# Rescheduling of the self-attention tail: one output projection moved to another PSUM bank, with the order of tensor-engine work and the waits around the last two tiles changed

A Trainium2 kernel in raw Bass, reviewed for correctness before it was run.

## The reference

~~~python
import numpy as np
import jax
import jax.numpy as jnp
def _softmax(x, axis=-1):
    return jax.nn.softmax(x, axis=axis)
def _gelu(x):
    return jax.nn.gelu(x, approximate=True)
def _silu(x):
    return jax.nn.silu(x)
def _sigmoid(x):
    return jax.nn.sigmoid(x)
def _layernorm(x, axis=-1, eps=1e-05):
    m = jnp.mean(x, axis=axis, keepdims=True)
    v = jnp.var(x, axis=axis, keepdims=True)
    return (x - m) / jnp.sqrt(v + eps)
def _scatter_add(tgt, idx, src, axis=0):
    return tgt.at[idx].add(src)
def _segment_sum(src, seg, n):
    return jax.ops.segment_sum(src, seg, n)
kernel_name = 'mk_perceiver_d1_seqx_r8_f3dbed'
def setup_inputs(seed: int=0):
    np.random.seed(seed)
    _w = jnp.asarray
    def _rec_inputs():
        import jax
        import jax.numpy as jnp
        _rk = jax.random.key(seed)
        x = -0.0003929 + 0.9999 * jax.random.normal(jax.random.fold_in(_rk, 1), (16, 64, 256), jnp.float32)
        _lenS = 64 - jax.random.randint(jax.random.fold_in(_rk, 7), (16,), 0, max(1, 64 // 4) + 1, jnp.int32)
        _lenS2 = 1601 - jax.random.randint(jax.random.fold_in(_rk, 8), (16,), 0, max(1, 1601 // 4) + 1, jnp.int32)
        _ctx_2048P = jax.random.normal(jax.random.fold_in(_rk, 11), (16, 16, 256), jnp.float32)
        _ctx_2048c = jax.random.dirichlet(jax.random.fold_in(_rk, 511), 0.3 * jnp.ones((16,), jnp.float32), (16, 1601))
        _ctx_2048t = jnp.einsum('bsk,bkd->bsd', _ctx_2048c, _ctx_2048P)
        _ctx_2048t = _ctx_2048t * jax.lax.rsqrt(jnp.mean(jnp.square(_ctx_2048t)) + 1e-12) * 0.953939
        ctx_2048 = -1.39393e-06 + 0.999914 * (_ctx_2048t + 0.3 * jax.random.normal(jax.random.fold_in(_rk, 611), (16, 1601, 256), jnp.float32))
        itok_BxS_0_1023 = jax.random.randint(jax.random.fold_in(_rk, 12), (16, 64), 0, 128, jnp.int32)
        return (x, ctx_2048, itok_BxS_0_1023)
    x, ctx_2048, itok_BxS_0_1023 = _rec_inputs()
    def _L0_xattn_setup():
        import jax, jax.numpy as jnp
        import numpy as np
        B, Lq, Lk = (2, 512, 128)
        Q_DIM, KV_DIM = (256, 256)
        H, HD = (16, 128)
        KVC, QC, R = (64, 96, 64)
        LOOKBACK = 8
        NEG = -1e+30
        def _rope(x, L):
            half = x.shape[-1] // 2
            inv_freq = 1.0 / 10000.0 ** (jnp.arange(half, dtype=jnp.float32) / half)
            ang = jnp.arange(L, dtype=jnp.float32)[:, None] * inv_freq
            cos, sin = (jnp.cos(ang), jnp.sin(ang))
            x1, x2 = (x[..., :half], x[..., half:])
            return jnp.concatenate([x1 * cos - x2 * sin, x1 * sin + x2 * cos], axis=-1)
        key = jax.random.key(seed)
        ks = jax.random.split(key, 11)
        def w(k, shape, fan_in):
            return jax.random.normal(k, shape, jnp.float32) / np.sqrt(fan_in).astype(np.float32)
        return {'q': jax.random.normal(ks[0], (B, Lq, Q_DIM), jnp.float32), 'kv': jax.random.normal(ks[1], (B, Lk, KV_DIM), jnp.float32), 'seg_id': jnp.sort(jax.random.randint(ks[2], (B, Lq), 0, Lk), axis=-1), 'W_kvc': w(ks[3], (KV_DIM, KVC), KV_DIM), 'W_dq': w(ks[4], (Q_DIM, QC), Q_DIM), 'W_uq': w(ks[5], (QC, H * HD), QC), 'W_qr': w(ks[6], (QC, H * R), QC), 'W_uk': w(ks[7], (KVC, H * HD), KVC), 'W_kr': w(ks[8], (KVC, R), KVC), 'W_uv': w(ks[9], (KVC, H * HD), KVC), 'W_o': w(ks[10], (H * HD, Q_DIM), H * HD)}
    _L0_xattn_all = _L0_xattn_setup()
    _L0_xattn_in = {k: v for k, v in _L0_xattn_all.items() if k in ('W_kvc', 'W_dq', 'W_uq', 'W_qr', 'W_uk', 'W_kr', 'W_uv', 'W_o')}
    del _L0_xattn_all
    def _L0_attn_setup():
        import jax, jax.numpy as jnp
        import numpy as np
        HEADS = 16
        key = jax.random.key(seed)
        ks = jax.random.split(key, 5)
        B, T, D = (2, 256, 256)
        s = 0.02
        return {'x': jax.random.normal(ks[0], (B, T, D), dtype=jnp.float32), 'Wq': jax.random.normal(ks[1], (D, D), dtype=jnp.float32) * s, 'Wk': jax.random.normal(ks[2], (D, D), dtype=jnp.float32) * s, 'Wv': jax.random.normal(ks[3], (D, D), dtype=jnp.float32) * s, 'Wo': jax.random.normal(ks[4], (D, D), dtype=jnp.float32) * s}
    _L0_attn_all = _L0_attn_setup()
    _L0_attn_in = {k: v for k, v in _L0_attn_all.items() if k in ('Wq', 'Wk', 'Wv', 'Wo')}
    del _L0_attn_all
    def _L0_ffn_setup():
        import jax, jax.numpy as jnp
        import numpy as np
        E, TOPK, H, I, NSH = (8, 2, 256, 640, 2)
        B, S = (2, 128)
        key = jax.random.key(seed)
        ks = jax.random.split(key, 8)
        sc = 0.02
        return {'x': jax.random.normal(ks[0], (B, S, H), dtype=jnp.float32), 'w_router': jax.random.normal(ks[1], (E, H), dtype=jnp.float32), 'wg': jax.random.normal(ks[2], (E, I, H), dtype=jnp.float32) * sc, 'wu': jax.random.normal(ks[3], (E, I, H), dtype=jnp.float32) * sc, 'wd': jax.random.normal(ks[4], (E, H, I), dtype=jnp.float32) * sc, 'sg': jax.random.normal(ks[5], (NSH, I, H), dtype=jnp.float32) * sc, 'su': jax.random.normal(ks[6], (NSH, I, H), dtype=jnp.float32) * sc, 'sd': jax.random.normal(ks[7], (NSH, H, I), dtype=jnp.float32) * sc}
    _L0_ffn_all = _L0_ffn_setup()
    _L0_ffn_in = {k: v for k, v in _L0_ffn_all.items() if k in ('w_router', 'wg', 'wu', 'wd', 'sg', 'su', 'sd')}
    del _L0_ffn_all
    return {'x': x, 'ctx_2048': ctx_2048, 'itok_BxS_0_1023': itok_BxS_0_1023, 'L0_xattn_W_kvc': _L0_xattn_in['W_kvc'], 'L0_xattn_W_dq': _L0_xattn_in['W_dq'], 'L0_xattn_W_uq': _L0_xattn_in['W_uq'], 'L0_xattn_W_qr': _L0_xattn_in['W_qr'], 'L0_xattn_W_uk': _L0_xattn_in['W_uk'], 'L0_xattn_W_kr': _L0_xattn_in['W_kr'], 'L0_xattn_W_uv': _L0_xattn_in['W_uv'], 'L0_xattn_W_o': _L0_xattn_in['W_o'], 'L0_attn_Wq': _L0_attn_in['Wq'], 'L0_attn_Wk': _L0_attn_in['Wk'], 'L0_attn_Wv': _L0_attn_in['Wv'], 'L0_attn_Wo': _L0_attn_in['Wo'], 'L0_ffn_w_router': _L0_ffn_in['w_router'], 'L0_ffn_wg': _L0_ffn_in['wg'], 'L0_ffn_wu': _L0_ffn_in['wu'], 'L0_ffn_wd': _L0_ffn_in['wd'], 'L0_ffn_sg': _L0_ffn_in['sg'], 'L0_ffn_su': _L0_ffn_in['su'], 'L0_ffn_sd': _L0_ffn_in['sd']}
def reference(x, ctx_2048, itok_BxS_0_1023, L0_xattn_W_kvc, L0_xattn_W_dq, L0_xattn_W_uq, L0_xattn_W_qr, L0_xattn_W_uk, L0_xattn_W_kr, L0_xattn_W_uv, L0_xattn_W_o, L0_attn_Wq, L0_attn_Wk, L0_attn_Wv, L0_attn_Wo, L0_ffn_w_router, L0_ffn_wg, L0_ffn_wu, L0_ffn_wd, L0_ffn_sg, L0_ffn_su, L0_ffn_sd):
    import jax
    import jax.numpy as jnp
    def _L0_xattn_ref(q, kv, seg_id, W_kvc, W_dq, W_uq, W_qr, W_uk, W_kr, W_uv, W_o):
        import jax, jax.numpy as jnp
        import numpy as np
        B, Lq, Lk = (2, 512, 128)
        Q_DIM, KV_DIM = (256, 256)
        H, HD = (16, 128)
        KVC, QC, R = (64, 96, 64)
        LOOKBACK = 8
        NEG = -1e+30
        def _rope(x, L):
            half = x.shape[-1] // 2
            inv_freq = 1.0 / 10000.0 ** (jnp.arange(half, dtype=jnp.float32) / half)
            ang = jnp.arange(L, dtype=jnp.float32)[:, None] * inv_freq
            cos, sin = (jnp.cos(ang), jnp.sin(ang))
            x1, x2 = (x[..., :half], x[..., half:])
            return jnp.concatenate([x1 * cos - x2 * sin, x1 * sin + x2 * cos], axis=-1)
        b, lq, _ = q.shape
        lk = kv.shape[1]
        kv_c = kv @ W_kvc
        q_c = q @ W_dq
        q_nope = (q_c @ W_uq).reshape(b, lq, H, HD).transpose(0, 2, 1, 3)
        q_rope = (q_c @ W_qr).reshape(b, lq, H, R).transpose(0, 2, 1, 3)
        k_nope = (kv_c @ W_uk).reshape(b, lk, H, HD)
        v = (kv_c @ W_uv).reshape(b, lk, H, HD)
        k_rope = kv_c @ W_kr
        q_rope = _rope(q_rope, lq)
        k_rope = _rope(k_rope, lk)
        scale = 1.0 / np.sqrt(HD + R).astype(np.float32)
        scores = (jnp.einsum('bhqd,bkhd->bhqk', q_nope, k_nope) + jnp.einsum('bhqr,bkr->bhqk', q_rope, k_rope)) * scale
        k_ids = jnp.arange(lk)[None, None, :]
        qs = seg_id[:, :, None]
        good = (k_ids <= qs) & (k_ids >= qs - LOOKBACK)
        scores = jnp.where(good[:, None, :, :], scores, NEG)
        attn = jax.nn.softmax(scores, axis=-1)
        out = jnp.einsum('bhqk,bkhd->bqhd', attn, v).reshape(b, lq, H * HD)
        return out @ W_o
    def _L0_attn_ref(x, Wq, Wk, Wv, Wo):
        import jax, jax.numpy as jnp
        import numpy as np
        HEADS = 16
        B, T, _ = x.shape
        H = HEADS
        Dh = Wq.shape[1] // H
        q = (x @ Wq).reshape(B, T, H, Dh)
        k = (x @ Wk).reshape(B, T, H, Dh)
        v = (x @ Wv).reshape(B, T, H, Dh)
        scores = jnp.einsum('bthd,bshd->bhts', q, k)
        mask = jnp.tril(jnp.ones((T, T), dtype=scores.dtype))
        scores = scores * mask
        attn = jax.nn.softmax(scores / T ** 0.5, axis=-1)
        out = jnp.einsum('bhts,bshd->bthd', attn, v).reshape(B, T, H * Dh)
        return out @ Wo
    def _L0_ffn_ref(x, w_router, wg, wu, wd, sg, su, sd):
        import jax, jax.numpy as jnp
        import numpy as np
        E, TOPK, H, I, NSH = (8, 2, 256, 640, 2)
        B, S = (2, 128)
        b, s, h = x.shape
        xt = x.reshape(-1, h)
        T = xt.shape[0]
        logits = jnp.einsum('th,eh->te', xt.astype(jnp.float32), w_router.astype(jnp.float32))
        scores = jax.nn.sigmoid(logits)
        topk_w, topk_i = jax.lax.top_k(scores, TOPK)
        topk_w = topk_w / jnp.sum(topk_w, axis=-1, keepdims=True)
        comb = jnp.zeros((T, E), dtype=xt.dtype)
        comb = comb.at[jnp.arange(T)[:, None], topk_i].add(topk_w.astype(xt.dtype))
        gate = jax.nn.silu(jnp.einsum('th,eih->tei', xt, wg))
        up = jnp.einsum('th,eih->tei', xt, wu)
        expert_out = jnp.einsum('tei,ehi->teh', gate * up, wd)
        out = jnp.einsum('te,teh->th', comb, expert_out)
        sgate = jax.nn.silu(jnp.einsum('th,jih->tji', xt, sg))
        sup = jnp.einsum('th,jih->tji', xt, su)
        out = out + jnp.einsum('tji,jhi->th', sgate * sup, sd)
        return out.reshape(b, s, h)
    x = x + _L0_xattn_ref(_layernorm(x, axis=-1), ctx_2048, itok_BxS_0_1023, L0_xattn_W_kvc, L0_xattn_W_dq, L0_xattn_W_uq, L0_xattn_W_qr, L0_xattn_W_uk, L0_xattn_W_kr, L0_xattn_W_uv, L0_xattn_W_o)
    x = x + _L0_attn_ref(_layernorm(x, axis=-1), L0_attn_Wq, L0_attn_Wk, L0_attn_Wv, L0_attn_Wo)
    x = x + _L0_ffn_ref(_layernorm(x, axis=-1), L0_ffn_w_router, L0_ffn_wg, L0_ffn_wu, L0_ffn_wd, L0_ffn_sg, L0_ffn_su, L0_ffn_sd)
    return x
_drawn_inputs = setup_inputs
def setup_inputs(seed=0):
    import zlib
    import numpy as np
    out = dict(_drawn_inputs(seed))
    spreads = {}
    factors = {'L0_attn_Wq': 8.0,
     'L0_attn_Wk': 8.0,
     'L0_ffn_w_router': 4.164,
     'L0_ffn_wg': 3.617,
     'L0_ffn_wu': 3.596,
     'L0_ffn_wd': 3.584}
    for name, (base, spread) in spreads.items():
        noise = np.random.default_rng([zlib.crc32(name.encode()), seed]).standard_normal(out[name].shape)
        drawn = base * np.exp(spread * noise) if base else spread * noise
        out[name] = jnp.asarray(drawn.astype(out[name].dtype))
    for name, factor in factors.items():
        out[name] = (out[name] * factor).astype(out[name].dtype)
    return out
~~~

## The kernel before

This version passed the check below.

Parts that the change does not touch are left out, as marked.

~~~python
from contextlib import ExitStack
import numpy as np
import concourse.bass as bass
from concourse import mybir
F32 = mybir.dt.float32
BF16 = mybir.dt.bfloat16
I32 = mybir.dt.int32
U32 = mybir.dt.uint32
ALU = mybir.AluOpType
ACT = mybir.ActivationFunctionType
AX = mybir.AxisListType
P = 128
B, LQ, D = 16, 64, 256
LK = 1601
T = B * LQ
NT = T // P
KT = D // P
TB = P // LQ
H, HD, KVC, QC, R = 16, 128, 64, 96, 64
NP_ = H // 2
LOOKBACK = 8
NEG = -1e30
XSCALE = float(1.0 / np.sqrt(np.float32(HD + R)))
EPS = 1e-5
DH = D // H
SSCALE = 1.0 / LQ ** 0.5
E, TOPK, I, NSH = 8, 2, 640, 2
IC = I // P
CA = 3 * P
WX = KT * 2 * I + IC * D
UR = P // 2
NU = -(-((T * TOPK + E * (UR - 1)) // UR) // 2)
STEPS = T // UR
GU = KT * 2 * I
ZC = 16
PAIRS = [(j, i) for j in range(NSH) for i in range(0, NT, 2)]
GF = NT // 2 + 1
MF = GF * IC
MN = len(PAIRS) * IC
UP_BANK = [(0, 1, 3, 2)[m % 4] for m in range(MF)] + [(7, 0, 2)[m % 3] for m in range(MN - MF)]
CT_BANK = (3, 3, 6, 7)
Y_BANK = [(5, 5), (4, 4), (5, 5), (4, 4), (5, 5), (1, 1), (3, 3), (4, 5)]
WARM_UP = 9
CHUNKS = -(-LK // P)
LAST = LK - P
SEEN = (CHUNKS - 1) * P - LAST
HEAD = {"reload": 32, "stats": 3, "power": 1, "norm": 1, "xT": 1, "xT_out": 1, "qc": 1, "qc_out": 1,
        "y": 1, "y_out": 1, "rotate": 2, "qT": 1, "qT_out": 1}
CHUNK = {"ctx": 64, "window": 4, "kv": 1, "kv_out": 1, "krotate": 2, "kT": 1, "kT_out": 1}
# ... lines 50 to 52 left out
TAIL = {"divide": 2, "uT": 1, "uT_out": 1, "project": 1, "join": 4, "power2": 1, "keep": 1}
FIRST = {"fold": 1, "fold_out": 1}
CLEAR = {"clear": 1}
HEAD_STEPS, CHUNK_STEPS, TAIL_STEPS = (sum(x.values()) for x in (HEAD, CHUNK, TAIL))
TILE_STEPS = HEAD_STEPS + CHUNKS * CHUNK_STEPS + TAIL_STEPS
FIRST_STEPS = sum(FIRST.values())
ALL_STEPS = FIRST_STEPS + NT * TILE_STEPS + sum(CLEAR.values())
PACK_A = {"ident": P, "rope_c": 2 * R, "rope_s": 2 * R, "sel": TB * P // 2, "keypos": P}
PACK_B = {"tril": LQ, "hmask": 4, "w_router": KT * E, "ones": P, "before": P, "rank": E, "upto": E * E, "steps_of": STEPS,
# ... lines 62 to 65 left out
def build(nc, dram):
    with ExitStack() as ctx:
        def sb(name, shape, dt=F32):
            return ctx.enter_context(nc.sbuf_tensor(name, shape, dt))
        def sem(name):
            return ctx.enter_context(nc.semaphore(name))
        ps = ctx.enter_context(nc.psum_tensor("ps", [P, 8, 512], F32))
# ... lines 73 to 138 left out
        QT = cut(TB, H, LQ)
# ... lines 140 to 143 left out
        PT = cut(TB, NP_, P)
        rec = sb("rec", [P, TB, NP_])
        Un = cut(TB, NP_, KVC)
        UT = cut(NP_ // 2, 2, P)
# ... lines 148 to 154 left out
        OT = ctxT[:, 1].rearrange("p h (b q) -> p h b q", b=TB)
# ... lines 156 to 227 left out
        S = {n: sem(n) for n in names}
# ... lines 229 to 236 left out
        OC = TB * (2 * DH + 1)
# ... lines 238 to 256 left out
        def chunks(eng, do):
            with eng.Fori(0, CHUNKS - 1) as c:
                do(c, False)
            do(CHUNKS - 1, True)
        def general(eng, tile, first=None, clear=None):
            eng.wait_ge(far_ready, 1)
            flag = eng.value_load(far_i[0:1, 0:1], min_val=0, max_val=1)
            with eng.If(flag > 0):
# ... lines 265 to 274 left out
                with eng.Fori(0, NT) as i:
                    tile(i)
                if clear is not None:
                    clear()
                eng.wait_ge(g_step, ALL_STEPS)
        def after(eng, s, count):
            if not isinstance(count, int) or count > 0:
                eng.wait_ge(s, count)
        @block.sync
        def _(sp):
# ... lines 285 to 298 left out
            def g_tile(i):
# ... lines 300 to 302 left out
                def g_chunk(c, last):
                    Stage(sp, "CHUNK", "ctx", i, c)
                    rows = slice(LAST, LK) if last else bass.ds(c * P, P)
                    for b in range(TB):
                        sp.dma_start(ctxT[:, b], dram["ctxT"][TB * i + b].rearrange("(k p) n -> p k n", p=P)[:, :, rows]
# ... lines 308 to 330 left out
            for e in range(E // 2, E):
                sp.dma_start(w_routed[:, e, :], dram["w_routed"][e]).then_inc(late_in, 16)
            sp.wait_ge(x3_done, NT)
            for e in range(E // 4, E // 2):
                sp.dma_start(w_routed[:, e, :], dram["w_routed"][e]).then_inc(late_in, 16)
# ... lines 336 to 378 left out
        def _(pool):
# ... lines 380 to 428 left out
            for k in range(TOPK):
                for i in range(NT):
                    pool.wait_ge(up_hid, 8 + (k * NT + i) * 12 // (TOPK * NT))
                    pool.indirect_dma_start(dram["x_slots"], bass.IndirectOffsetOnAxis(ap=slot_i[:, k, i:i + 1], axis=0),
                                            xn3[:, i, :], None).then_inc(scattered, 16)
            pool.wait_ge(y_out, 16 * NU)
            pool.wait_ge(scattered, 16 * TOPK * NT)
            for i in range(NT):
                pool.wait_ge(up_hid, MF + 2 + i * 9 // 8)
                for k in range(TOPK):
                    pool.indirect_dma_start(got[k][:, i, :], None, dram["y_slots"],
                                            bass.IndirectOffsetOnAxis(ap=slot_i[:, k, i:i + 1], axis=0)).then_inc(gathered[i], 16)
        @block.vector
        def _(dve):
            steps = [0, 0]
            def link(ins, base=0):
                steps[0] += 1
                ins.then_inc(dve_step, 1)
                dve.wait_ge(dve_step, base + steps[0])
            def join(i, link_, b, done):
                link_(dve.tensor_tensor(xr[:], x_sb[:, i, :], ps[:, b, 0:D], ALU.add))
                link_(dve.bn_stats(bn[:], xr[:]))
                dve.tensor_tensor(x_sb[:, i, :], x_sb[:, i, :], ps[:, b, 0:D], ALU.add).then_inc(done, 1)
                link_(dve.bn_aggr(mv1[:], bn[:]))
                dve.tensor_tensor(mv[:, i, :], mv1[:], eps[:], ALU.add).then_inc(mv_ready, 1)
            def stats(i):
# ... lines 455 to 481 left out
            def values_at(b):
                return ps[:, 4 + 2 * b:6 + 2 * b, 0:4 * (KVC + 1)].rearrange("p b (h c) -> p b h c", c=KVC + 1)
            def front_k(i, link_):
                dve.wait_ge(kv_raw, i + 1)
                after(dve, kT_ps, i)
                link_(rotate_k(rope_c, 1, rope_s, 1))
                dve.tensor_tensor(Ktok[:, :, KVC:], Ktok[:, :, KVC:], kr_t[:], ALU.add).then_inc(krope, 1)
            def query_compressed(i):
# ... lines 490 to 502 left out
            def maxima(i, b):
                s = scores_at(b)
                for g in range(2):
                    n = slice(4 * g, 4 * g + 4)
                    dve.wait_ge(s_ps, 2 * TB * i + 2 * b + g + 1)
                    dve.tensor_reduce(neg_top[:, b, n], s[:, n], AX.X, ALU.min).then_inc(top_ready, 1)
            def divided(i, b, link_):
                dve.wait_ge(exp_done, TB * i + b + 1)
                link_(dve.reciprocal(rec[:, b, :], sums[:, b, :]))
                dve.tensor_tensor(Pb[:, b], Pb[:, b], rec[:, b, :].unsqueeze(2).to_broadcast([P, NP_, P]),
                                  ALU.mult).then_inc(p_done, 1)
            def residual(i, link_, b=5):
                dve.wait_ge(proj_ps, i + 1)
                join(i, link_, b, x2_done)
            def b_queries_work():
                q = ps[:, 2, 0:KT * P].rearrange("p (k b q) -> p k b q", k=KT, b=TB)
                for j in range(4):
                    last = dve.tensor_scalar(qm[:, :, :, j, :], q, hmask[:, j:j + 1], None, ALU.mult)
                return last
            def b_queries(i):
# ... lines 523 to 530 left out
            def b_maximum(i):
# ... lines 532 to 535 left out
                b_top().then_inc(bmax, 1)
            def last_body(i, link_):
                normed(0, 5, xn, bT_ps, bxn, 0)
                maxima(i, 0)
                divided(i, 0, link_)
                b_queries(0)
                maxima(i, 1)
                normed(1, 7, xn, bT_ps, bxn, 1)
                divided(i, 1, link_)
                residual(i - 1, link_)
                b_maximum(0)
                b_queries(1)
                normed(2, 9, xn, bT_ps, bxn, 2)
            def body(i, link_, behind, more):
                maxima(i, 0)
                query_compressed(i + 1)
                if more:
                    link_(dve.bn_stats(bn[:], x_sb[:, i + 2, :]))
                divided(i, 0, link_)
                if more:
                    link_(dve.bn_aggr(mv1[:], bn[:]))
                    dve.tensor_tensor(mv[:, i + 2, :], mv1[:], eps[:], ALU.add).then_inc(mv_ready, 1)
                front_k(i + 1, link_)
                front_rotate(i + 1)
                maxima(i, 1)
                front_rotated(i + 1)
                if not behind:
                    for j in range(2):
                        dve.wait_ge(absorb_m_ps, j + 1)
                        dve.tensor_copy(w_m[:, 2 * j:2 * j + 2, :].rearrange("p j d -> p (j d)"), ps[:, 4 + j, :]).then_inc(absorb_m, 1)
                divided(i, 1, link_)
                front_qt(i + 1)
                if more:
                    normed(i + 2, 3 if isinstance(i, int) and i == 0 else 2 * i + 2, xn, xT_ps, xn_ready, i + 2)
                if behind:
                    residual(i - 1, link_)
            normed(0, 1, xn, xT_ps, xn_ready, 0)
            dve.wait_ge(const_in, 16)
            dve.wait_ge(seg_in, 16)
            link(dve.tensor_copy(seg[:], seg_i[:]))
            dve.tensor_scalar(far[:, 0:NT], seg[:], float(P - 1), None, ALU.is_gt)
            link(dve.tensor_scalar(far[:, NT:2 * NT], seg[:], 0.0, None, ALU.is_lt))
            dve.tensor_reduce(far_n[:], far[:], AX.X, ALU.max).then_inc(flag_set, 1)
            link(dve.tensor_scalar(seg[:], seg[:], -LOOKBACK / 2, None, ALU.add))
            link(dve.tensor_tensor(dist, keypos[:].unsqueeze(1).to_broadcast([P, NT, P]),
                                   seg[:].unsqueeze(2).to_broadcast([P, NT, P]), ALU.subtract))
            link(dve.tensor_tensor(dist, dist, dist, ALU.mult))
            dve.tensor_scalar(win[:], dist, (LOOKBACK / 2) ** 2, -NEG, ALU.is_gt, ALU.mult).then_inc(win_ready, 1)
            dve.wait_ge(flag_ps, 1)
            dve.tensor_scalar(far_i[:], ps[0:1, 5, 0:1], -2.0, 1.0, ALU.mult, ALU.min).then_inc(far_ready, 1)
            front_k(0, link)
            front_rotate(0)
            front_rotated(0)
            def g_tile(i):
# ... lines 590 to 593 left out
                dve.memset(acc, 0.0)
                dve.tensor_scalar(segc[:], seg[:, bass.ds(i, 1)], float(P), None, ALU.add)
                stage.end(dve.tensor_tensor(g_mv[:], mv1[:], eps[:], ALU.add))
                stage = Stage(dve, "HEAD", "norm", i)
# ... lines 598 to 601 left out
                def g_chunk(c, last):
                    stage = Stage(dve, "CHUNK", "window", i, c)
                    stage.step(dve.tensor_scalar(segc[:], segc[:], float(P - SEEN if last else P), None, ALU.subtract))
                    stage.step(dve.tensor_scalar(gdist, keypos[:], segc[:], None, ALU.subtract))
                    stage.step(dve.tensor_tensor(gdist, gdist, gdist, ALU.mult))
                    first = SEEN if last else 0
                    if last:
                        dve.memset(gwin[:, 0:first], -3e38)
# ... lines 610 to 631 left out
                stage.end(dve.tensor_tensor(Un, acc[:, :, :, 0:KVC], rec[:].unsqueeze(3).to_broadcast([P, TB, NP_, KVC]),
                                            ALU.mult))
                stage = Stage(dve, "TAIL", "join", i)
                stage.step(dve.tensor_tensor(xr[:], x_sb[:, i, :], ps[:, 7, 0:D], ALU.add))
                stage.step(dve.bn_stats(bn[:], xr[:]))
# ... lines 637 to 639 left out
                stage = Stage(dve, "TAIL", "keep", i)
                dve.tensor_scalar(mv[:, i, :], g_mv[:], 0.0, None, ALU.add)
                stage.end(dve.tensor_scalar(rstd[:, bass.ds(i, 1)], g_rstd[:], 0.0, None, ALU.add))
            def g_clear():
                stage = Stage(dve, "CLEAR", "clear", NT)
                stage.end(dve.memset(w_uv, 0.0))
            general(dve, g_tile, None, g_clear)
            front_qt(0)
            dve.wait_ge(x_in, 16)
            normed(1, 2, xn, xT_ps, xn_ready, 1)
            body(0, link, False, True)
            body(1, link, True, True)
            base = steps[0]
            K = 8
            with dve.Fori(2, NT - 2) as i:
                n = [0]
                def in_loop(ins):
                    n[0] += 1
                    ins.then_inc(dve_step, 1)
                    dve.wait_ge(dve_step, (i - 2) * K + (base + n[0]))
                body(i, in_loop, True, True)
                assert n[0] == K, n[0]
            steps[0] = base + K * (NT - 4)
            body(NT - 2, link, True, False)
            dve.wait_ge(moe_in, 16)
            last_body(NT - 1, link)
            residual(NT - 1, link, 7)
            def values_of(rows):
                return ps[rows, 6:8, 0:NP_ // 2 * OC].rearrange("p g (n b c) -> p g n b c", n=NP_ // 2, b=TB)
            def b_divide(i, link_):
                dve.wait_ge(bo_ps, i + 1)
                link_(dve.reciprocal(srec[:].rearrange("p (g n) b -> p g n b", g=2), values_of(slice(0, P))[:, :, :, :, 2 * DH]))
                for h in range(2):
                    q = slice(LQ * h, LQ * h + LQ)
                    for b in range(TB):
                        o = values_of(q)[:, :, :, b, DH * h:DH * h + DH]
                        last = dve.tensor_tensor(On[q, b].rearrange("p (g n) c -> p g n c", g=2), o,
                                                 srec[q, :, b].rearrange("p (g n) -> p g n", g=2).unsqueeze(3).to_broadcast(
                                                     [LQ, 2, NP_ // 2, DH]), ALU.mult)
                last.then_inc(bon, 1)
            def b_residual(i, link_):
                dve.wait_ge(bproj_ps, i + 1)
                join(i, link_, 5, x3_done)
            def b_body(i, link_, ahead, next_, behind):
                if ahead and not (isinstance(i, int) and i == 0):
                    normed(i + 2, 2 * NT, xn, bT_ps, bxn, i + 2)
                if behind:
                    b_residual(i - 2, link_)
                if next_:
                    b_maximum(i + 1)
                if ahead:
                    b_queries(i + 2)
                b_divide(i, link_)
            b_body(0, link, True, True, False)
            b_body(1, link, True, True, False)
            base = steps[0]
            K = 4
            with dve.Fori(2, NT - 2) as i:
                n = [0]
                def in_loop(ins):
                    n[0] += 1
                    ins.then_inc(dve_step, 1)
                    dve.wait_ge(dve_step, (i - 2) * K + (base + n[0]))
                b_body(i, in_loop, True, True, True)
                assert n[0] == K, n[0]
            steps[0] = base + K * (NT - 4)
            def c_norm(i):
                dve.tensor_scalar(xn3[:, i, :], x_sb[:, i, :], mv[:, i, 0:1], rstd[:, i:i + 1],
                                  ALU.subtract, ALU.mult).then_inc(c_xn3, 1)
            def c_norms(lo, hi, batch):
                dve.wait_ge(rstd_ready, 2 * NT + batch)
                for i in range(lo, hi):
                    c_norm(i)
            def product(m):
                dve.wait_ge(up_sil, m + 1)
                dve.tensor_tensor(hidT_ring[m % 4], sil_ring[m % 2], ps[:, UP_BANK[m], D:2 * D], ALU.mult).then_inc(up_hid, 1)
            b_residual(NT - 4, link)
            b_maximum(NT - 1)
            c_norms(0, 2, 1)
            b_divide(NT - 2, link)
            b_residual(NT - 3, link)
            c_norms(2, 4, 1)
            b_divide(NT - 1, link)
            product(0)
            b_residual(NT - 2, link)
            c_norms(4, 6, 2)
            product(1)
            b_residual(NT - 1, link)
            c_norms(6, NT, 3)
            product(2)
            dve.wait_ge(lg_ps, 1)
            dve.tensor_scalar(logit[:].rearrange("p n e -> p (n e)"), ps[:, 4, 0:NT * E], -1.0, 87.0,
                              ALU.mult, ALU.min).then_inc(lg, 1)
            product(3)
            every = [P, NT, E]
            def over(t):
                return t.unsqueeze(2).to_broadcast(every)
            def along(t):
                return t.unsqueeze(1).to_broadcast(every)
            dve.wait_ge(moe_in, 16)
            dve.wait_ge(e_done, 1)
            link(dve.tensor_scalar(score[:], score[:], 1.0, None, ALU.add))
            link(dve.reciprocal(score[:], score[:]))
            src = score
            for k in range(TOPK):
                link(dve.tensor_reduce(top[:, k, :], src[:], AX.X, ALU.max))
                link(dve.tensor_tensor(pref[:], src[:], over(top[:, k, :]), ALU.is_equal))
                link(dve.tensor_tensor(pref[:], pref[:], along(rank[:]), ALU.mult))
                link(dve.tensor_reduce(first[:], pref[:], AX.X, ALU.max))
                link(dve.tensor_tensor(pick[:, k], pref[:], over(first[:]), ALU.is_equal))
                if k == 0:
                    link(dve.scalar_tensor_tensor(rest[:], pick[:, 0], -2.0, score[:], ALU.mult, ALU.add))
                    src = rest
                    product(4)
            link(dve.tensor_tensor(picked[:], pick[:, 0], pick[:, 1], ALU.add))
            dve.tensor_reduce(mine[:], picked[:].rearrange("p n e -> p e n"), AX.X, ALU.add).then_inc(picked_done, 1)
            link(dve.tensor_tensor(total[:], top[:, 0, :], top[:, 1, :], ALU.add))
            link(dve.reciprocal(total[:], total[:]))
            for k in range(TOPK):
                dve.tensor_tensor(gate[:, k, :], top[:, k, :], total[:], ALU.mult)
# ... lines 760 to 767 left out
            def slots():
# ... lines 769 to 775 left out
                link(dve.tensor_reduce(owner[:], cmp[:], AX.X, ALU.add))
                link(dve.tensor_scalar(owner_i[:], owner[:], float(E - 1), None, ALU.min))
                dve.tensor_copy(slot_i[:], slot[:]).then_inc(slots_done, 1)
            def unit(n):
# ... lines 780 to 843 left out
        def _(act):
# ... lines 845 to 998 left out
            qt_hi_out(0)
            body(0, False)
            with act.Fori(1, NT - 1) as i:
                body(i, True)
            last_body(NT - 1)
            def b_OT_out(i):
                act.wait_ge(bT_ps, i + 4)
                act.copy(OT.rearrange("p h b q -> p b h q"),
                         ps[:, 2, D:2 * D].rearrange("p (b h q) -> p b h q", b=TB, h=2)).then_inc(bot_done, 1)
            def b_exp(i):
                act.wait_ge(bsub, i + 1)
                act.activation(pr[:], sc[:], ACT.Exp, scale=SSCALE).then_inc(bp_done, 1)
            def b_step(i, parity, ahead, next_, behind):
                if ahead:
                    b_xT_out(i + 2)
# ... lines 1014 to 1023 left out
            b_exp(0)
            b_step(0, 0, True, True, False)
            b_step(1, 1, True, True, True)
            with act.Fori(0, (NT - 4) // 2) as n:
                for parity in range(2):
                    b_step(2 * n + (2 + parity), parity, True, True, True)
            def c_xT_out(g):
                act.wait_ge(c_xT_ps, g + 1)
# ... lines 1032 to 1037 left out
            act.wait_ge(zeroed, 16 * ZC)
            b_step(NT - 2, 0, False, True, True)
            c_xT_out(0)
            b_step(NT - 1, 1, False, False, True)
            gated(0)
            gated(1)
# ... lines 1044 to 1084 left out
        def _(pe):
# ... lines 1086 to 1117 left out
            def scores_work(b, half_, window):
                at = ps[:, 4 + 2 * b + half_, :]
                pe.matmul(at.rearrange("p (n k) -> p n k", k=P), sel[:, b, :], window.unsqueeze(1).to_broadcast([P, 4, P]),
                          start=True, stop=False)
                for n in range(4):
                    h = 2 * (4 * half_ + n)
                    last = pe.matmul(at[:, n * P:(n + 1) * P], QT[:, b, h:h + 2, :], KTb[:, b, :], start=False, stop=n == 3)
                return last
            def pT_work(b):
# ... lines 1127 to 1208 left out
            def b_x_work():
                for k in range(KT):
                    last = transpose(ps[:, 2, k * P:(k + 1) * P], xn[:, k * P:(k + 1) * P])
                return last
            def b_transposes(x, o):
                if o is not None:
                    pe.wait_ge(bon, o + 1)
                    for b in range(TB):
                        last = transpose(ps[:, 2, D + b * P:D + (b + 1) * P], On[:, b])
                if x is not None:
                    pe.wait_ge(bxn, x + 1)
                    after(pe, bqm, x)
# ... lines 1221 to 1246 left out
            def b_scores_work():
# ... lines 1248 to 1261 left out
                return last
            def b_scores(i):
                pe.wait_ge(bk_done, i + 1)
                pe.wait_ge(bqm, i + 1)
                after(pe, bs_used, i)
                b_scores_work().then_inc(bs_ps, 1)
            def last_body(i):
                scores(i, 0)
                pe.wait_ge(aw_in, 16)
                b_transposes(0, None)
                values(i - 1, 1)
                b_qkv(0)
                probs_T(i, 0)
                scores(i, 1)
                project(i - 1)
                b_transposes(1, None)
                values(i, 0)
                probs_T(i, 1)
                b_scores(0)
                b_q(1)
                values(i, 1)
                b_kv(1)
                project(i, 7)
            def body(i, behind):
# ... lines 1286 to 1295 left out
                if behind:
                    project(i - 1)
                else:
                    pe.wait_ge(wv_in, 16)
                    pe.wait_ge(pt_done, 1)
# ... lines 1301 to 1341 left out
                stage = Stage(pe, "HEAD", "qT", i)
                qT_work(0)
                stage.end(qT_work(1))
                def g_chunk(c, last):
                    for name, work in (("kv", kv_work), ("kT", kT_work)):
                        stage = Stage(pe, "CHUNK", name, i, c)
                        stage.end(work())
                    for b in range(TB):
                        stage = Stage(pe, "CHUNK", f"scores{b}", i, c)
                        scores_work(b, 0, gwin[:])
                        stage.end(scores_work(b, 1, gwin[:]))
                        stage = Stage(pe, "CHUNK", f"pT{b}", i, c)
                        stage.end(pT_work(b))
                        stage = Stage(pe, "CHUNK", f"values{b}", i, c)
                        stage.end(values_work(b))
                chunks(pe, g_chunk)
                stage = Stage(pe, "TAIL", "uT", i)
                uT_work(0)
                stage.end(uT_work(1))
                stage = Stage(pe, "TAIL", "project", i)
                stage.end(project_work())
            def g_first():
                stage = Stage(pe, "FIRST", "fold", 0)
                for j in range(NP_ // 2):
                    last = fold_work(j, 4 + j)
                stage.end(last)
            general(pe, g_tile, g_first)
            k_T(0)
            q_T(0, 0, qt_lo_ps)
            q_T(0, 1, qt_hi_ps)
            pe.wait_ge(win_ready, 1)
            body(0, False)
            pe.wait_ge(absorb_m, 4)
            body(1, True)
            with pe.Fori(2, NT - 1) as i:
                body(i, True)
            last_body(NT - 1)
            def b_probs_T(i):
                pe.wait_ge(bp_done, i + 1)
                after(pe, x3_done, i - 1)
                for n in range(NP_):
                    last = transpose(ps[:, 4 + n // 4, (n % 4) * P:(n % 4 + 1) * P], pr[:, n])
                last.then_inc(bpt_ps, 1)
            def b_values(i, parity):
                if isinstance(i, int) and i == 0:
                    pe.wait_ge(x2_done, NT)
                pe.wait_ge(bpt_done, i + 1)
                pe.wait_ge(bv_done, i + 1)
                for r in range(2):
                    for g in range(2):
                        for j in range(2):
                            pair = 4 * g + 2 * r + j
                            for h in range(2):
                                q = slice(LQ * h, LQ * h + LQ)
                                last = pe.matmul(ps[q, 6 + g, (2 * r + j) * OC:(2 * r + j + 1) * OC],
                                                 prT[:, 4 * r + 2 * g + j, q], v_ext[:, parity, pair], start=True, stop=True)
                last.then_inc(bo_ps, 1)
            def b_project(i):
                pe.wait_ge(bot_done, i + 1)
                for h in range(2):
                    last = pe.matmul(ps[:, 5, 0:D], OT[:, h], a_wo[:, h, :], start=h == 0, stop=h == 1)
                last.then_inc(bproj_ps, 1)
            def b_step(i, parity, ahead, next_, behind):
                if next_:
                    b_scores(i + 1)
                b_transposes(i + 2 if ahead else None, i - 1 if behind else None)
                b_probs_T(i)
                if ahead:
                    b_qkv(i + 2)
                b_values(i, parity)
                if behind:
                    b_project(i - 1)
            b_step(0, 0, True, True, False)
            b_step(1, 1, True, True, True)
            with pe.Fori(0, (NT - 4) // 2) as n:
                for parity in range(2):
                    b_step(2 * n + (2 + parity), parity, True, True, True)
            def ranks():
                pe.wait_ge(picked_done, 1)
                flat = picked[:].rearrange("p n e -> p (n e)")
                pe.matmul(ps[:, 7, 0:NT * E], before[:], flat, start=True, stop=False)
                for ago in range(1, NT):
                    pe.matmul(ps[:, 7, ago * E:NT * E], ones[:], flat[:, 0:(NT - ago) * E], start=False, stop=ago == NT - 1)
                pe.matmul(ps[:, 7, NT * E:(NT + 1) * E], ones[:], mine[:], start=True, stop=True).then_inc(rank_ps, 1)
            def shared_up(m):
                j, i = PAIRS[m // IC]
                after(pe, up_hid, m - (3 if m < MF else 2))
                for half_, c in enumerate((0, I)):
                    for k in range(KT):
                        at = k * 2 * I + c + m % IC * P
                        last = pe.matmul(ps[:, UP_BANK[m], half_ * D:(half_ + 1) * D].rearrange("p (n t) -> p n t", n=2),
                                         w_shared[:, j, at:at + P], xT_all[:, i:i + 2, k, :], start=k == 0, stop=k == KT - 1)
                last.then_inc(up_ps, 1)
            def shared_down(m):
                g, c = m // IC, m % IC
                apart = Y_BANK[g][0] != Y_BANK[g][1]
                pe.wait_ge(up_hid, m + 1)
                if c == 0:
                    after(pe, added, g - 1)
                for n in range(2):
                    last = pe.matmul(ps[:, Y_BANK[g][n], n * D:(n + 1) * D], hidT_ring[m % 4][:, n * P:(n + 1) * P],
                                     w_shared[:, PAIRS[g][0], GU + c * D:GU + (c + 1) * D], start=c == 0 and (n == 0 or apart), stop=c == IC - 1 and (n == 1 or apart))
                    if c == IC - 1 and (n == 1 or apart):
                        last.then_inc(add_ps, 1)
            def c_transposes(g):
                pe.wait_ge(c_xn3, 2 * g + 2)
                if g == 1:
                    pe.wait_ge(c_xT, 1)
                for i in (2 * g, 2 * g + 1):
                    for k in range(KT):
                        c = ((i % 2) * KT + k) * P
                        last = transpose(ps[:, CT_BANK[g], c:c + P], xn3[:, i, k * P:(k + 1) * P])
                last.then_inc(c_xT_ps, 1)
            def logits(g):
                pe.wait_ge(c_xT, g + 1)
                for i in (2 * g, 2 * g + 1):
                    for k in range(KT):
                        for q in range(0, P, P // 4):
                            last = pe.matmul(ps[q:q + P // 4, 4, i * E:(i + 1) * E], xT_all[:, i, k, q:q + P // 4],
                                             w_router[:, k, :], start=k == 0, stop=k == KT - 1)
                return last
            b_step(NT - 2, 0, False, True, True)
            pe.wait_ge(bk_done, NT)
            pe.wait_ge(bv_done, NT)
            c_transposes(0)
            b_transposes(None, NT - 2)
            b_probs_T(NT - 1)
            pe.wait_ge(ws_in, 16)
            pe.wait_ge(bs_used, NT)
            pe.wait_ge(c_xT, 1)
            shared_up(0)
            b_values(NT - 1, 1)
            b_project(NT - 2)
            shared_up(1)
            b_transposes(None, NT - 1)
            c_transposes(1)
            pe.wait_ge(x3_done, NT - 1)
            b_project(NT - 1)
            c_transposes(2)
            pe.wait_ge(c_xT, 2)
            shared_up(2)
            c_transposes(3)
            pe.wait_ge(bot_done, NT)
            shared_up(3)
            pe.wait_ge(x3_done, NT)
            shared_down(0)
            pe.wait_ge(moe_in, 16)
            for g in range(NT // 2):
                last = logits(g)
            last.then_inc(lg_ps, 1)
            def hidden_T(n):
                pe.wait_ge(hid_a, n + 1)
                pe.wait_ge(hid_b, n + 1)
                after(pe, hT_b, n)
                for c in range(IC):
                    last = transpose(ps[:, 4 + c // 3, (c % 3) * P:(c % 3 + 1) * P], hid[:, c * P:(c + 1) * P])
                last.then_inc(hT_ps, 1)
            def first_expert(u):
                return pe.value_load(owner_i[0:1, 2 * u:2 * u + 1], min_val=0, max_val=E - 1)
            def pair_up(e, parity, b, c, lo, hi):
                for k in range(KT):
                    at = k * 2 * I + c + lo
                    for w, rows in ((w_routed[:, e, at:at + hi - lo], slice(0, UR)),
                                    (b_up[parity][:, at:at + hi - lo], slice(UR, P))):
                        last = pe.matmul(ps[rows, b, 0:hi - lo], xnT[:, k, rows], w, start=k == 0, stop=k == KT - 1)
                return last
            def pair_a(u, e, more):
                after(pe, hid_a, u)
                pair_up(e, u % 2, 0, 0, 0, CA)
                ahead = first_expert(u + 1) if more else None
                pair_up(e, u % 2, 2, I, 0, CA).then_inc(ga_ps, 1)
                return ahead
# ... lines 1514 to 1573 left out
def rope_tables():
    half = R // 2
    inv = (np.float32(1.0) / np.float32(10000.0) ** (np.arange(half, dtype=np.float32) / np.float32(half))).astype(np.float32)
    ang = np.arange(LK, dtype=np.float32)[:, None] * inv
    c, s = np.cos(ang), np.sin(ang)
    return np.concatenate([c, c], 1).astype(np.float32), np.concatenate([-s, s], 1).astype(np.float32)
def constants():
# ... lines 1581 to 1585 left out
    for b in range(TB):
        sel[:, b, :] = (part[:, None] // LQ == b) & (part[:, None] % LQ == part[None, :] % LQ)
    return {
        "ident": np.eye(P, dtype=np.float32),
# ... lines 1590 to 1592 left out
        "keypos": np.broadcast_to(np.arange(P, dtype=np.float32), (P, P)),
        "tril": (np.arange(LQ)[None, :] <= pos[:, None]).astype(np.float32),
        "ones": np.ones((P, P), np.float32),
        "before": (part[:, None] < part[None, :]).astype(np.float32),
        "rank": np.broadcast_to(E - np.arange(E, dtype=np.float32), (P, E)),
        "upto": np.broadcast_to(np.tril(np.ones((E, E), np.float32)).reshape(E * E), (P, E * E)),
# ... lines 1599 to 1602 left out
def laid_out(inputs):
# ... lines 1604 to 1616 left out
    pack = lambda table: np.concatenate([c[n] for n in table], 1)
    a_wo = s("Wo").reshape(NP_, 2, DH, D).transpose(0, 2, 1, 3).reshape(P, 2, D)
    return {
        "x": a["x"].reshape(T, D),
# ... lines 1621 to 1628 left out
        "w_qr": g("W_qr").reshape(QC, H, R),
        "a_w": np.concatenate([flat(rows(s("Wq"))), flat(rows(s("Wk"))), flat(rows(s("Wv"))), flat(a_wo)], 1),
        "w_routed": expert(*(a["L0_ffn_" + n] for n in ("wg", "wu", "wd"))),
        "w_shared": expert(*(a["L0_ffn_" + n] for n in ("sg", "su", "sd"))).transpose(1, 0, 2),
    }
def kernel(**inputs):
    import concourse.bacc as bacc
    from concourse.bass_utils import run_bass_kernel_spmd
    nc = bacc.Bacc("TRN2", target_bir_lowering=False, num_devices=1)
    arrays, dram = {}, {}
    for name, a in laid_out(inputs).items():
        a = np.ascontiguousarray(a)
        arrays["in_" + name] = a
        dram[name] = nc.dram_tensor("in_" + name, a.shape, mybir.dt.from_np(a.dtype), kind="ExternalInput").ap()
    for name in ("x_slots", "y_slots"):
        dram[name] = nc.dram_tensor(name, (NU * P, D), F32, kind="Internal").ap()
    dram["out"] = nc.dram_tensor("out_0_dram", (T, D), F32, kind="ExternalOutput").ap()
# ... lines 1646 to 1649 left out
~~~

## The change

Near the end of the self-attention phase, the probability transposes of the last tile use banks 4 and 5, and so had to wait until the residual add had read an earlier projection out of bank 5. The change sends the projection of tile NT-3 to bank 3 and tells the matching residual to read it there. The wait in `b_probs_T` can then be one tile looser. The projection is also issued before the value products of tile NT-2, so that the tensor engine has work while the probability copies finish.

~~~diff
--- before.py
+++ after.py
@@ -676,11 +676,11 @@
                         last = dve.tensor_tensor(On[q, b].rearrange("p (g n) c -> p g n c", g=2), o,
                                                  srec[q, :, b].rearrange("p (g n) -> p g n", g=2).unsqueeze(3).to_broadcast(
                                                      [LQ, 2, NP_ // 2, DH]), ALU.mult)
                 last.then_inc(bon, 1)
-            def b_residual(i, link_):
+            def b_residual(i, link_, b=5):
                 dve.wait_ge(bproj_ps, i + 1)
-                join(i, link_, 5, x3_done)
+                join(i, link_, b, x3_done)
             def b_body(i, link_, ahead, next_, behind):
                 if ahead and not (isinstance(i, int) and i == 0):
                     normed(i + 2, 2 * NT, xn, bT_ps, bxn, i + 2)
                 if behind:
@@ -716,9 +716,9 @@
             b_residual(NT - 4, link)
             b_maximum(NT - 1)
             c_norms(0, 2, 1)
             b_divide(NT - 2, link)
-            b_residual(NT - 3, link)
+            b_residual(NT - 3, link, 3)
             c_norms(2, 4, 1)
             b_divide(NT - 1, link)
             product(0)
             b_residual(NT - 2, link)
@@ -1377,9 +1377,9 @@
                 body(i, True)
             last_body(NT - 1)
             def b_probs_T(i):
                 pe.wait_ge(bp_done, i + 1)
-                after(pe, x3_done, i - 1)
+                after(pe, x3_done, min(i - 1, NT - 3) if isinstance(i, int) else i - 1)
                 for n in range(NP_):
                     last = transpose(ps[:, 4 + n // 4, (n % 4) * P:(n % 4 + 1) * P], pr[:, n])
                 last.then_inc(bpt_ps, 1)
             def b_values(i, parity):
@@ -1395,12 +1395,12 @@
                                 q = slice(LQ * h, LQ * h + LQ)
                                 last = pe.matmul(ps[q, 6 + g, (2 * r + j) * OC:(2 * r + j + 1) * OC],
                                                  prT[:, 4 * r + 2 * g + j, q], v_ext[:, parity, pair], start=True, stop=True)
                 last.then_inc(bo_ps, 1)
-            def b_project(i):
+            def b_project(i, b=5):
                 pe.wait_ge(bot_done, i + 1)
                 for h in range(2):
-                    last = pe.matmul(ps[:, 5, 0:D], OT[:, h], a_wo[:, h, :], start=h == 0, stop=h == 1)
+                    last = pe.matmul(ps[:, b, 0:D], OT[:, h], a_wo[:, h, :], start=h == 0, stop=h == 1)
                 last.then_inc(bproj_ps, 1)
             def b_step(i, parity, ahead, next_, behind):
                 if next_:
                     b_scores(i + 1)
@@ -1459,11 +1459,15 @@
                         for q in range(0, P, P // 4):
                             last = pe.matmul(ps[q:q + P // 4, 4, i * E:(i + 1) * E], xT_all[:, i, k, q:q + P // 4],
                                              w_router[:, k, :], start=k == 0, stop=k == KT - 1)
                 return last
-            b_step(NT - 2, 0, False, True, True)
+            b_scores(NT - 1)
+            b_transposes(None, NT - 3)
+            b_probs_T(NT - 2)
             pe.wait_ge(bk_done, NT)
             pe.wait_ge(bv_done, NT)
+            b_project(NT - 3, 3)
+            b_values(NT - 2, 0)
             c_transposes(0)
             b_transposes(None, NT - 2)
             b_probs_T(NT - 1)
             pe.wait_ge(ws_in, 16)
~~~

## The check

The check is the build for the chip, then a run in the instruction-level simulator with its race detector on. The run must end, and the outputs must be finite and agree with the reference within bounds. The ways it can end:

A. it passes
B. a data race: two accesses to the same memory (SBUF, PSUM or DRAM) that nothing orders, a PSUM bank conflict among them
C. a semaphore race: a wait that different increments can meet, or an increment or clear that is not ordered with a wait and can change what the wait sees
D. deadlock or hang: instructions wait on each other for ever, whether the build finds the cycle, the simulator stops, or the run times out
E. NaN or inf turns up in an output or on the way
F. wrong values: finite, but they differ from the reference by more than the check allows
G. a read of memory that was never written or still holds another tile's data, or an access out of bounds
H. the build refuses the kernel: no space, an operand or instruction that the hardware rules do not allow, or a check of the builder such as low-precision accumulation
I. the chip stops the program with an error

## The review, before the run

NT = 8, so the tiles concerned are 5, 6 and 7. Only the tail after the `Fori` is reordered.

**Bank 3, the new home of projection 5 (highest risk).** The tensor queue now runs:
- `b_scores(7)`, `b_transposes(None, 5)`, `b_probs_T(6)`
- the waits on `bk_done` and `bv_done`
- `b_project(5, 3)`, `b_values(6, 0)`, `c_transposes(0)`

`b_project(NT - 3, 3)` writes `ps[:, 3, 0:D]`. Its reader is the vector engine's `b_residual(NT - 3, link, 3)`. There `join` reads the bank twice: once for `xr`, and once for the in-place add that raises `x3_done` to 6.

`CT_BANK = (3, 3, 6, 7)`, so `c_transposes(0)` also writes bank 3. For tiles 0 and 1 and k = 0, 1 the column start `((i % 2) * KT + k) * P` is 0, 128, 256 and 384. The whole bank is covered, including columns 0:256 of the projection.

The only wait in `c_transposes(0)` is `pe.wait_ge(c_xn3, 2 * g + 2)`, which is `c_xn3 >= 2`. The `c_xT` wait applies only to g == 1.

The vector engine's order is `b_residual(4)`, `b_maximum(7)`, `c_norms(0, 2, 1)`, `b_divide(6)`, `b_residual(5, bank 3)`. The second increment of `c_xn3` therefore comes before `b_divide(6)` and before the read of bank 3. It proves only x3_done >= 5, and the overwrite needs x3_done >= 6.

No other wait fills the gap:
- `b_values(6)` waits on `bpt_done` and `bv_done`. Neither can imply residual 5, because `b_divide(6)` comes ahead of that residual and itself waits for `b_values(6)` through `bo_ps`.
- `b_probs_T(7)` comes after the transposes, and its wait is now x3_done >= 5.

Once `b_values(6)` is issued, the transposes may start at once. The vector engine still has a linked reciprocal and four multiplies to do before it reads the bank. The likely order is overwrite first, so `join` would add transposed `xn3` data to x. In any order, a tensor-engine write and a vector-engine read of one bank are unordered.

A second overlap follows. `c_xT_out(0)` lets the scalar engine read bank 3 after `c_xT_ps >= 1`, and nothing orders that against `join`. The Trainium skill page on PSUM counts two engines in one bank and quadrant as a collision, reads against reads included.

In the version before, projection 5 sat in bank 5, so `c_transposes(0)` in bank 3 did not touch it.

**Bank 5.** `b_probs_T(7)` now waits for x3_done >= 5. That covers projection 4, the last one left in bank 5. The earlier transposes in banks 4 and 5 were read before `b_values(6)` passed `bpt_done >= 7`. `b_project(6)` follows `b_values(7)` and its `bpt_done >= 8`. `b_project(7)` keeps the x3_done >= 7 wait. Safe.

**Older contents of bank 3.** `bk_done` and `bv_done` at NT still precede the new projection write. Safe.

**OT and bank 2.** `b_project(5)` waits for `bot_done >= 6`. The next `b_OT_out(6)` needs `b_transposes(None, 6)`, which is later in the tensor queue. Safe.

**Banks 6 and 7.** `b_values(6)` comes after `b_transposes(None, 5)`, whose `bon >= 6` shows that `b_divide(5)` has finished. Safe.

**Counts.** `bproj_ps`, `bo_ps`, `bT_ps`, `bpt_ps` and `c_xT_ps` keep the same number and order of increments. `min(i - 1, NT - 3)` differs from `i - 1` only for the integer 7.

**Deadlock.** `b_project(5)` needs `bot_done >= 6`, which of the tensor engine's own work needs nothing later than the transposes already issued. No cycle was found.

**Build and numerics.** Shapes, dtypes and start/stop flags are unchanged, and bank 3 holds the 256 columns.

The least trusted place is `c_transposes(0)` directly after the new sequence. It needs a wait that proves residual 5 done, such as x3_done >= 6, which the vector order cannot give before `b_divide(6)`, or projection 5 and these transposes need separate banks. The overwritten sum would also give wrong values, but the race detector should report the unordered pair first.

A 3%, B 90%, C 1%, D 2%, E 0.5%, F 2.5%, G 0.5%, H 0.3%, I 0.2%

Forecast: B

## The result

The version failed with a data race.

~~~text
PsumBankConflict: PSUM bank conflict (core 0): DVE READ(ps) and the earlier PE WRITE(ps) both use PSUM bank 3, partitions 0-31, and nothing orders them: the earlier instruction is PE instruction #1208 and engine DVE is only synchronized with PE instructions through #1204. Two engines may not access one 2048-byte PSUM bank within the same 32-partition quadrant at the same time, reads included and whether or not their bytes overlap (here partitions 0-127 on PE and 0-127 on DVE): the bank is one single-ported RAM per partition and the hardware does not arbitrate. On trn2 the NEFF runs to completion and NRT reports TRAINIUM_NC_ERROR_TYPE_PSUM_COLLISION (NRT_EXEC_COMPLETED_WITH_ERR, code 1004), a colliding read can return corrupted data and a colliding Activation or DVE write is mostly dropped; measured for every pairing of a PE write, an Activation read or write and a DVE read or write in one block, clean across quadrants and across banks. Order the two with a semaphore wait, or put them on different banks. (neuron-cc's scheduler fences such pairs, in a pass concourse does not run; Tile serializes the accesses to each PSUM bank.)
Prior Instruction I-4222 :  PE Matmult out=[dt.float32@ps_set+1920:[[4096, 128], [1, 128]]] in=[dt.float32@consts_a_set:[[640, 128], [1, 128]], dt.float32@x_up_set+384:[[2560, 128], [1, 128]]] start_tensor_calc=True stop_tensor_calc=True is_transpose=True tile_size=(128, 128) tile_position=(0, 0)  update:S[c_xT_ps]++1
Current Instruction I-2014 : DVE TensorTensor wait:S[bproj_ps]>=6 out=[dt.float32@xr_set:[[256, 128], [1, 256]]] in=[dt.float32@x_sb_set+1280:[[2048, 128], [1, 256]], dt.float32@ps_set+1536:[[4096, 128], [1, 256]]] op=AluOpType.add  update:S[dve_step]++1
~~~

## The repair

A later version passed the same check. Against the failing version:

~~~diff
--- before.py
+++ after.py
@@ -32,19 +32,19 @@
 NU = -(-((T * TOPK + E * (UR - 1)) // UR) // 2)
 STEPS = T // UR
 GU = KT * 2 * I
 ZC = 16
 PAIRS = [(j, i) for j in range(NSH) for i in range(0, NT, 2)]
 GF = NT // 2 + 1
 MF = GF * IC
 MN = len(PAIRS) * IC
 UP_BANK = [(0, 1, 3, 2)[m % 4] for m in range(MF)] + [(7, 0, 2)[m % 3] for m in range(MN - MF)]
-CT_BANK = (3, 3, 6, 7)
+CT_BANK = (1, 3, 6, 7)
 Y_BANK = [(5, 5), (4, 4), (5, 5), (4, 4), (5, 5), (1, 1), (3, 3), (4, 5)]
 WARM_UP = 9
 CHUNKS = -(-LK // P)
 LAST = LK - P
 SEEN = (CHUNKS - 1) * P - LAST
 HEAD = {"reload": 32, "stats": 3, "power": 1, "norm": 1, "xT": 1, "xT_out": 1, "qc": 1, "qc_out": 1,
         "y": 1, "y_out": 1, "rotate": 2, "qT": 1, "qT_out": 1}
 CHUNK = {"ctx": 64, "window": 4, "kv": 1, "kv_out": 1, "krotate": 2, "kT": 1, "kT_out": 1}
 for _b in range(TB):
@@ -1461,29 +1461,30 @@
                                              w_router[:, k, :], start=k == 0, stop=k == KT - 1)
                 return last
             b_scores(NT - 1)
             b_transposes(None, NT - 3)
             b_probs_T(NT - 2)
             pe.wait_ge(bk_done, NT)
             pe.wait_ge(bv_done, NT)
             b_project(NT - 3, 3)
             b_values(NT - 2, 0)
+            pe.wait_ge(bs_used, NT)
             c_transposes(0)
             b_transposes(None, NT - 2)
             b_probs_T(NT - 1)
             pe.wait_ge(ws_in, 16)
-            pe.wait_ge(bs_used, NT)
             pe.wait_ge(c_xT, 1)
             shared_up(0)
             b_values(NT - 1, 1)
             b_project(NT - 2)
             shared_up(1)
             b_transposes(None, NT - 1)
+            pe.wait_ge(x3_done, NT - 2)
             c_transposes(1)
             pe.wait_ge(x3_done, NT - 1)
             b_project(NT - 1)
             c_transposes(2)
             pe.wait_ge(c_xT, 2)
             shared_up(2)
             c_transposes(3)
             pe.wait_ge(bot_done, NT)
             shared_up(3)
~~~

## Which parts matter

Each of these was run through the same check:

- only the part of the repair at lines 41 to 41 (from `CT_BANK = (3, 3, 6, 7)`) of the failing version: passed the check
- only the part of the repair at lines 1470 to 1470 (from `c_transposes(0)`) of the failing version: failed with a data race, as before
- only the part of the repair at lines 1474 to 1474 (from `pe.wait_ge(bs_used, NT)`) of the failing version: failed with a data race, as before
- only the part of the repair at lines 1481 to 1481 (from `c_transposes(1)`) of the failing version: failed with a data race, as before

## Why

The change gives projection NT-3 (tile 5, since NT = 8) a new home in bank 3: `b_project(NT - 3, 3)` writes `ps[:, 3, 0:D]`, and `b_residual(NT - 3, link, 3)` reads it. Bank 3 already had another user in the same stretch. With `CT_BANK = (3, 3, 6, 7)`, `c_transposes(0)` writes bank 3 at columns 0, 128, 256 and 384, which is the whole bank.

On the tensor engine the new order is `b_project(NT - 3, 3)`, `b_values(NT - 2, 0)`, `c_transposes(0)`. The only wait in `c_transposes(0)` is `pe.wait_ge(c_xn3, 2 * g + 2)`, that is c_xn3 >= 2. On the vector engine, `c_norms(0, 2, 1)` raises `c_xn3` to 2 before `b_divide(NT - 2, link)`, and the read of bank 3 comes after that. The wait therefore shows only that residual 4 is done (x3_done = 5), while the overwrite needs residual 5 (x3_done = 6).

The message fits this pair:
- **The read.** It waits for `S[bproj_ps]>=6`. It reads `x_sb_set+1280`, which is 5 x 256, so tile 5. It reads `ps_set+1536`, which is 3 x 512, so the start of bank 3. This is the first add in `join`.
- **The write.** It goes to `ps_set+1920`, bank 3 column 384, and carries the `c_xT_ps` increment. This is the last of the four transposes in `c_transposes(0)`.
- **The known order.** The vector engine is synchronized through #1204, and the write is #1208. The gap of four equals the four transposes. This fits `b_divide(NT - 2)` having waited on `bo_ps` from `b_values(NT - 2, 0)`, if each transpose takes one number and the wait takes none.

The reported write does not touch columns 0:256; it is a bank conflict. The two transposes of tile 0 do overwrite those columns, so the projection itself is also unprotected.

The deciding line of the repair is `CT_BANK = (1, 3, 6, 7)`. It moves `c_transposes(0)` to bank 1, and alone it passed. It is a cure: the projection and these transposes no longer share a bank, so neither the collision nor the overwrite between them remains.

The other three parts each failed alone as before. The earlier `pe.wait_ge(bs_used, NT)` does not imply residual 5, and removing its later copy adds no order. The new `pe.wait_ge(x3_done, NT - 2)` stands after `c_transposes(0)`, too late for this write. `c_transposes(1)` still writes bank 3, but its c_xn3 >= 4 comes from `c_norms(2, 4, 1)`, after residual 5 in the vector queue, which agrees with the one-line repair passing without that wait.

Not settled: what orders bank 1's earlier users before the moved transposes. `b_scores_work` and `b_maximum` are partly or wholly left out. In the passing one-line run the detector found no unordered pair there, even with the `bs_used` wait left in its old place. Adding x3_done >= 6 before `c_transposes(0)` instead would also order the pair by the code; not run.

## On a chip

It would very likely do harm on a chip. The Trainium skill's page on PSUM says a tensor-engine write and a vector-engine access in one bank and quadrant at the same time are not arbitrated: the run ends with a collision error (status 1004) and colliding reads mostly return wrong data. By the code, transposes that finish before the read also replace columns 0:256 of the projection, so x for tile 5 would be wrong even without a same-cycle collision; no chip run of this kernel is shown.

## The review in hindsight

The review was right in cause and letter. The deciding step was to place `c_norms(0, 2, 1)` against the bank 3 read in the vector queue: "The second increment of `c_xn3` therefore comes before `b_divide(6)` and before the read of bank 3. It proves only x3_done >= 5, and the overwrite needs x3_done >= 6." The tool's pair is the first such read and the last of that group of transposes.

It also expected the overwrite to come first, and the tool names the tensor-engine write as the earlier access.

There is a gap. `CT_BANK = (3, 3, 6, 7)` sends `c_transposes(1)` to bank 3 as well, and the review never checked that second writer against residual 5. It happens to be covered by c_xn3 >= 4, so the forecast does not change. `shared_up(2)`, which `UP_BANK` also sends to bank 3, was not checked either; it stands behind the wait for x3_done >= 7. The further overlap it names, a scalar-engine read of bank 3 in `c_xT_out(0)`, rests on a body of which only the wait is printed, and does not appear in the report.

## What to carry to other kernels

When a result is moved to another PSUM bank, list every later user of that bank, including those that reach it through a table such as `CT_BANK`, and find the wait that proves the moved result has been read. A wait on a semaphore from the reading engine counts only if its increment is on the read itself or comes after it in that engine's queue, and a later increment must show completion: one on a compute instruction or a drain does, one on a trailing nop does not by itself. Disjoint columns do not help: two engines in one bank and quadrant need an order, or separate banks or quadrants.
